# A change to a kernel

A Trainium2 kernel in raw Bass. Each change is traced through the code before it is run; then its result is given, and at the end why.

## The inputs

From the reference program:

~~~python
kernel_name = 'mk_adj_resnorm_d1_adj_r2_fb550d'
_drawn_inputs = setup_inputs
def setup_inputs(seed: int=0):
    np.random.seed(seed)
    _w = jnp.asarray
    def _rec_inputs():
        import jax
        import jax.numpy as jnp
        _gk = jax.random.key(seed)
        x = 7.22e-05 + 1 * jax.random.normal(jax.random.fold_in(_gk, 1), (2048, 512), jnp.float32)
        _w = (1.0 + jnp.arange(2048, dtype=jnp.float32)) ** (-0.5)
        _w = _w / _w.mean()
        _pij = jnp.clip(0.000976562 * _w[:, None] * _w[None, :], 0.0, 1.0)
        _a = jax.random.uniform(jax.random.fold_in(_gk, 2), (2048, 2048)) < _pij
        _a = jnp.logical_or(_a, jnp.swapaxes(_a, -1, -2))
        _a = jnp.logical_or(_a, jnp.eye(2048, dtype=bool))
        _af = _a.astype(jnp.float32)
        _d = jnp.maximum(_af.sum(-1), 1.0) ** (-0.5)
        _af = _af * _d[..., :, None] * _d[..., None, :]
        adj = _af
        return (x, adj)
    x, adj = _rec_inputs()
    def _L0_gnn_setup():
        import jax, jax.numpy as jnp
        import numpy as np
        N = 4096
        D = 512
        def adjacent_mat(adj):
            adj = adj + jnp.eye(adj.shape[0], dtype=adj.dtype)
            deg = jnp.sum(adj, axis=1)
            dinv = jnp.where(deg > 0, deg ** (-0.5), 0.0).astype(adj.dtype)
            return dinv[:, None] * adj * dinv[None, :]
        key = jax.random.key(seed)
        k1, k2 = jax.random.split(key)
        x = jax.random.normal(k1, (N, D), dtype=jnp.float32)
        Coefficient2 = 1e-08 * jnp.ones((N, N), dtype=jnp.float32)
        A = jax.random.uniform(k2, (N, N), dtype=jnp.float32)
        return {'x': x, 'Coefficient2': Coefficient2, 'A': A}
    _L0_gnn_all = _L0_gnn_setup()
    _L0_gnn_in = {k: v for k, v in _L0_gnn_all.items() if k in ()}
    del _L0_gnn_all
    return {'x': x, 'adj': adj}
def setup_inputs(seed=0):
    import zlib
    import numpy as np
    out = dict(_drawn_inputs(seed))
    spreads = {}
    factors = {}
    for name, (base, spread) in spreads.items():
        noise = np.random.default_rng([zlib.crc32(name.encode()), seed]).standard_normal(out[name].shape)
        drawn = base * np.exp(spread * noise) if base else spread * noise
        out[name] = jnp.asarray(drawn.astype(out[name].dtype))
    for name, factor in factors.items():
        out[name] = (out[name] * factor).astype(out[name].dtype)
    return out
~~~

## The kernel

This version passes the check below.

~~~python
def build(nc, x, adj, out):
    from contextlib import ExitStack
    import concourse.bass as bass
    from concourse import mybir
    F32, F32R = mybir.dt.float32, mybir.dt.float32r
    ALU = mybir.AluOpType
    ACT = mybir.ActivationFunctionType
    AXIS = mybir.AxisListType
    P = 128
    N, D = x.shape
    NB = N // P
    G = 4
    NR = NB - G
    CB = 4
    NC = NB // CB
    S = 32
    NS = P // S
    SLOTS = 6
    KEPT = 4
    F = 4
    PANEL = NB * P * F
    LOT = G * P * F
    EPS = 1e-5
    TINY = 1e-30
    REST = [3, 2, 1] + list(range(NR - 1, G - 1, -1))
    MADE = list(range(NR, NB)) + [0] + REST
    GROUPS = [3, 0, 2, 1]
    a_rows = adj.rearrange("(b p) (n c) -> b p n c", p=P, c=P)
    a_cols = adj.rearrange("(k p) (m c) -> m p k c", p=P, c=P)
    a_strips = adj.rearrange("(m q u) (g s c) -> m s q u g c", u=NS, q=S, s=NS, c=P)
    x_rows = x.rearrange("(b p) d -> b p d", p=P)
    out_rows = out.rearrange("(b p) d -> b p d", p=P)
    ctx = ExitStack()
    with ctx:
        place = [1152]
        def at(name, shape, dt, offset):
            return nc.alloc_sbuf_tensor_at(name, shape, dt, offset=offset)
        def room(size):
            offset = place[0]
            place[0] += -(-size // 32) * 32
            return offset
        def sb(name, shape, dt):
            size = F
            for n in shape[1:]:
                size *= n
            return at(name, shape, dt, room(size))
        def sem(name):
            return ctx.enter_context(nc.semaphore(name))
        u_hi = sb("u_hi", [P, NB, D], F32R)
        u_lo_at = room(NB * D * F)
        u_lo = at("u_lo", [P, NB, D], F32R, u_lo_at)
        u_x = at("u_x", [P, NB, D], F32, u_lo_at)
        store_at = room((NR - 1) * PANEL)
        store = at("store", [P, NR - 1, NB, P], F32, store_at)
        store_lo = at("store_lo", [P, NR - 1, NB, P], F32R, store_at)
        w_hi_at = room(2 * PANEL)
        w_hi = at("w_hi", [P, 2, NB, P], F32R, w_hi_at)
        early_at = place[0]
        col_slots = [sb(f"col_slot{j}", [P, NB - 2 - j, P], F32) for j in range(3)]
        c0_at = room(PANEL)
        c0 = at("c0", [P, NB, P], F32, c0_at)
        c0_lo = at("c0_lo", [P, NB, P], F32R, c0_at)
        col_acc = sb("col_acc", [P, NB - 1, P], F32)
        lots_at = room(KEPT * 2 * LOT)
        lots_s, lots_r = [[at(f"lots_{name}{j}", [P, n, 2, G, P], dt, where) for j, (n, where) in
                           enumerate(((KEPT, lots_at), (SLOTS - KEPT, w_hi_at + PANEL)))]
                          for name, dt in (("s", F32), ("r", F32R))]
        w_next = at("w_next", [P, NB, P], F32R, early_at)
        x_res = at("x_res", [P, 2, D], F32, early_at)
        y_out = at("y_out", [P, 2, D], F32, early_at + 2 * D * F)
        z3_at = early_at + PANEL
        z0_at = z3_at + 2 * CB * D * F
        z_raw_at = z0_at + 2 * CB * D * F
        z_raw = at("z_raw", [P, 2, 2, D], F32R, z_raw_at)
        assert z_raw_at + 2 * 2 * D * F <= place[0]
        def panel_at(p):
            return store_at + (p - 1) * PANEL
        z = {g: at(f"z{g}", [P, 2, CB, D], F32R, where) for g, where in
             ((3, z3_at), (0, z0_at), (2, panel_at(2)), (1, panel_at(10)))}
        strips = [at(f"strips{j}", [P, NS, NC, P], F32, panel_at(p)) for j, p in enumerate((1, 9))]
        turned = [at(f"turned{j}", [P, NB, P], F32, panel_at(p)) for j, p in enumerate((8, 7))]
        w2_lo = [at(f"w2_lo{j}", [P, NB, P], F32R, panel_at(p)) for j, p in enumerate((6, 5))]
        ident = sb("ident", [P, P], F32)
        ident2 = sb("ident2", [P, P], F32)
        ones = sb("ones", [P, 1], F32)
        mhalf = sb("mhalf", [P, 1], F32)
        part_sum = sb("part_sum", [P, NB, 5], F32)
        row_sum = sb("row_sum", [P, NB], F32)
        deg = sb("deg", [P, NB], F32)
        deg_pos = sb("deg_pos", [P, NB], F32)
        deg_safe = sb("deg_safe", [P, NB], F32)
        deg_pow = sb("deg_pow", [P, NB], F32)
        dinv = sb("dinv", [P, NB], F32)
        dinv_half = sb("dinv_half", [P, NB], F32)
        stats = sb("stats", [P, 2, 6], F32)
        mean_var = sb("mean_var", [P, 2, 2], F32)
        var_eps = sb("var_eps", [P, 2], F32)
        rstd = sb("rstd", [P, 2], F32)
        ps = ctx.enter_context(nc.psum_tensor("ps", [P, 8, CB * P], F32))
        acc_last = [ps[:, m] for m in range(G)]
        acc_first = ps[:, G]
        csum = ps[:, G + 1]
        tp = [ps[:, n].rearrange("p (b c) -> p b c", c=P) for n in (G + 2, G + 3)]
        parked = [ps[:, m].rearrange("p (b c) -> p b c", c=P) for m in range(G)]
        acc_rest = [ps[:, G + 3], csum, ps[:, G + 2], ps[:, 0]]
        acc2 = [ps[:, 1], ps[:, 2]]
        s_const = sem("constants_made")
        s_ident = sem("ident_made")
        s_in = [sem(f"step_loaded{k}") for k in range(NB)]
        s_in0 = [sem(f"step0_half_loaded{h}") for h in range(2)]
        s_x = [sem(f"x_loaded{k}") for k in range(NB)]
        s_tc = sem("cols_transposed")
        s_add = sem("row_chunk_added")
        s_c0 = sem("col0_chunk_added")
        s_d0 = sem("col0_diag_added")
        s_diag = sem("store_diag_added")
        s_diagl = sem("lot_diag_added")
        s_tm = sem("row_mirrored_in_psum")
        s_mir = sem("mirror_stored")
        s_mhi = sem("corner_hi_ready")
        s_mlo = sem("corner_lo_ready")
        s_near = sem("next_col_acc_made")
        s_ca = sem("last_col_acc_made")
        s_cb = sem("col_acc_made")
        s_ones = sem("col_sum_in_psum")
        s_rsum = sem("row_summed")
        s_deg = sem("deg_made")
        s_safe = sem("deg_safe_made")
        s_pos = sem("deg_pos_made")
        s_pow = sem("deg_pow_made")
        s_dinv = sem("dinv_made")
        s_dhalf = sem("dinv_half_made")
        s_uh = sem("u_hi_ready")
        s_ul = sem("u_lo_ready")
        s_whi = sem("lot_hi_ready")
        s_wlo = sem("lot_lo_ready")
        s_p0hi = sem("panel0_hi_ready")
        s_p0lo = sem("panel0_lo_ready")
        s_prod = sem("step_multiplied")
        s_hi = sem("rest_hi_ready")
        s_lo = sem("rest_lo_ready")
        s_mm = sem("rest_panel_done")
        s_zh = sem("z_hi_ready")
        s_zl = sem("z_lo_ready")
        s_zstrip = [sem(f"z_in_strips{j}") for j in range(2)]
        s_row2 = [sem(f"strips_loaded{j}") for j in range(2)]
        s_at = sem("strips_turned")
        s_hi2 = sem("hi2_ready")
        s_lo2 = sem("lo2_ready")
        s_mm2 = sem("panel2_done")
        s_xres = [sem(f"xres_loaded{j}") for j in range(2)]
        s_res = sem("residual_added")
        s_stat = sem("stats_made")
        s_var = sem("var_made")
        s_veps = sem("var_eps_made")
        s_rstd = sem("rstd_made")
        s_y = sem("y_normalised")
        s_out = [sem(f"out_stored{j}") for j in range(2)]
        block = ctx.enter_context(nc.Block())
        def slot_of(k):
            return KEPT + k if k < SLOTS - KEPT else k % KEPT
        def lot(k, lots, part):
            j = slot_of(k)
            return lots[0][:, j, part] if j < KEPT else lots[1][:, j - KEPT, part]
        def lot_sum(k):
            return lot(k, lots_s, 0)
        def lot_lo(k):
            return lot(k, lots_r, 0)
        def lot_hi(k):
            return lot(k, lots_r, 1)
        def row(k, b0, b1):
            if b1 == 1:
                return c0[:, 0:1]
            if b0 >= NR:
                return lot_sum(k)[:, b0 - NR:b1 - NR]
            return store[:, b0 - 1:b1 - 1, k]
        def col(k, b0, b1):
            return c0[:, b0:b1] if k == 0 else col_slots[(k - 1) % 3][:, b0 - k - 1:b1 - k - 1]
        def chunks_of(k):
            if k == 0:
                return [(0, 1), (1, 5), (5, 9), (9, NR), (NR, NB)]
            return [(b, min(b + CB, NR)) for b in range(k, NR, CB)] + [(max(k, NR), NB)]
        def chunk_at(k):
            return sum(len(chunks_of(j)) for j in range(k))
        def mirrors_of(k):
            return [(i, max(b0, k + 1), b1) for i, (b0, b1) in enumerate(chunks_of(k)) if b1 > k + 1]
        def mirror_at(k):
            return sum(len(mirrors_of(j)) for j in range(1, min(k, NR)))
        MIRRORS = mirror_at(NR)
        FIRST = chunks_of(0)[1:]
        FIRST = [(0, FIRST[0][1])] + FIRST[1:]
        def first_group(k):
            return next(n for n, (b0, b1) in enumerate(FIRST) if b0 <= k < b1)
        def near_chunk(k):
            return chunk_at(k) + next(i for i, (b0, b1) in enumerate(chunks_of(k)) if b0 <= k + 1 < b1) + 1
        def last_part(k):
            return (max(k + 2, NR), NB) if k + 2 < NB else None
        def main_part(k):
            return (k + 2, NR) if k + 2 < NR else None
        def last_parts(k):
            return sum(last_part(j) is not None for j in range(k))
        def main_parts(k):
            return sum(main_part(j) is not None for j in range(k))
        def hi_of(n):
            return w_next if n == 1 else w_hi[:, (n + 1) % 2 if n == 0 else n % 2]
        def w_hi2(j):
            return w_hi[:, 1 - j]
        def place_of(m):
            return S * (m % CB), m // CB
        def z_before(n):
            return 64 * (n // 2)
        @block.sync
        def _(sp):
            def load_first():
                h = 9
                sp.dma_start(c0[:, 1:h], a_cols[0, :, 1:h]).then_inc(s_in0[0], 16)
                sp.dma_start(c0[:, 0:1], a_rows[0, :, 0:1]).then_inc(s_in0[0], 16)
                sp.dma_start(store[:, 0:h - 1, 0], a_rows[0, :, 1:h]).then_inc(s_in0[0], 16)
                sp.dma_start(c0[:, h:NB], a_cols[0, :, h:NB]).then_inc(s_in0[1], 16)
                sp.dma_start(store[:, h - 1:NR - 1, 0], a_rows[0, :, h:NR]).then_inc(s_in0[1], 16)
                sp.dma_start(lot_sum(0), a_rows[0, :, NR:NB]).then_inc(s_in0[1], 16)
                sp.dma_start(u_x[:, 0], x_rows[0]).then_inc(s_x[0], 16)
            def load_step(k):
                if k < NR:
                    sp.dma_start(store[:, k - 1:NR - 1, k], a_rows[k, :, k:NR]).then_inc(s_in[k], 16)
                if k < NB - 1:
                    if k > 3:
                        sp.wait_ge(s_tc, chunk_at(k - 2))
                    sp.dma_start(col(k, k + 1, NB), a_cols[k, :, k + 1:NB]).then_inc(s_in[k], 16)
                if k >= SLOTS:
                    sp.wait_ge(s_prod, k - KEPT + 1)
                b = max(k, NR)
                sp.dma_start(lot_sum(k)[:, b - NR:G], a_rows[k, :, b:NB]).then_inc(s_in[k], 16)
                sp.dma_start(u_x[:, k], x_rows[k]).then_inc(s_x[k], 16)
            def z_to_strips(n):
                part, g = place_of(MADE[n])
                sp.wait_ge(s_zl, n + 1)
                for t in (0, 2, 1, 3):
                    sp.dma_start(z[g][part:part + S, :, t].bitcast(F32),
                                 z_raw[S * t:S * t + S, n % 2].bitcast(F32)).then_inc(s_zstrip[n % 2], 16)
            def load_strips(q, j):
                for s in (0, 2, 1, 3):
                    sp.dma_start(strips[j][S * s:S * s + S], a_strips[q, s]).then_inc(s_row2[j], 16)
            load_first()
            for k in range(1, NB):
                load_step(k)
            for n in range(NB):
                z_to_strips(n)
                if n == 7:
                    sp.wait_ge(s_mm, 3)
                    load_strips(0, 0)
                if n == 10:
                    sp.wait_ge(s_mm, 6)
                    load_strips(1, 1)
                if n == 12:
                    for j in range(2):
                        sp.dma_start(x_res[:, j], x_rows[j]).then_inc(s_xres[j], 16)
            def next_panel(q, j):
                sp.wait_ge(s_at, NC * (q + 1))
                load_strips(q + 2, j)
                sp.wait_ge(s_res, q + 1)
                sp.dma_start(x_res[:, j], x_rows[q + 2]).then_inc(s_xres[j], 16)
                store_out(q, j)
            def store_out(q, j):
                sp.wait_ge(s_y, q + 1)
                sp.dma_start(out_rows[q], y_out[:, j]).then_inc(s_out[j], 16)
            with sp.Fori(0, NB // 2 - 1) as i:
                for j in range(2):
                    next_panel(2 * i + j, j)
            for j in range(2):
                store_out(NB - 2 + j, j)
            for j in range(2):
                sp.wait_ge(s_out[j], 16 * (NB // 2))
        @block.gpsimd
        def _(pool):
            nc.gpsimd.memset(ones[:], 1.0).then_inc(s_const, 1)
            nc.gpsimd.memset(ident[:], 0.0).then_inc(s_const, 1)
            nc.gpsimd.memset(ident2[:], 0.0).then_inc(s_const, 1)
            nc.gpsimd.memset(mhalf[:], -0.5).then_inc(s_const, 1)
            nc.gpsimd.memset(col_acc[:], 0.0).then_inc(s_const, 1)
            pool.wait_ge(s_const, 5)
            for t, v in ((ident, 1.0), (ident2, 2.0)):
                nc.gpsimd.affine_select(out=t[:], in_=t[:], compare_op=ALU.not_equal, fill=v, base=0,
                                        pattern=[[-1, P]], channel_multiplier=1).then_inc(s_ident, 1)
            pool.wait_ge(s_ident, 2)
            def accumulate(k, b0, b1, signal):
                nc.gpsimd.tensor_tensor(col_acc[:, b0 - 1:b1 - 1], col_acc[:, b0 - 1:b1 - 1], row(k, b0, b1),
                                        ALU.add).then_inc(signal, 1)
            def invert_root(k):
                pool.wait_ge(s_safe, k + 1)
                nc.gpsimd.tensor_tensor(deg_pow[:, k:k + 1], deg_safe[:, k:k + 1], mhalf[:],
                                        ALU.pow).then_inc(s_pow, 1)
                pool.wait_ge(s_pow, k + 1)
                pool.wait_ge(s_pos, k + 1)
                nc.gpsimd.tensor_tensor(dinv[:, k:k + 1], deg_pow[:, k:k + 1], deg_pos[:, k:k + 1],
                                        ALU.mult).then_inc(s_dinv, 1)
            for k in range(NB):
                if k < NB - 1:
                    if k >= 1:
                        pool.wait_ge(s_ca, last_parts(k))
                        pool.wait_ge(s_cb, main_parts(k))
                    pool.wait_ge(s_add, near_chunk(k))
                    accumulate(k, k + 1, k + 2, s_near)
                if last_part(k):
                    pool.wait_ge(s_add, chunk_at(k + 1))
                    accumulate(k, *last_part(k), s_ca)
                invert_root(k)
                if main_part(k):
                    accumulate(k, *main_part(k), s_cb)
                if 1 <= k < NR:
                    diag = store[:, k - 1, k]
                    nc.gpsimd.tensor_tensor(diag, diag, ident2[:], ALU.add).then_inc(s_diag, 1)
            def rstd_of(q, j):
                pool.wait_ge(s_veps, q + 1)
                nc.gpsimd.tensor_tensor(rstd[:, j:j + 1], var_eps[:, j:j + 1], mhalf[:], ALU.pow).then_inc(s_rstd, 1)
            with pool.Fori(0, NB // 2) as i:
                for j in range(2):
                    rstd_of(2 * i + j, j)
        @block.tensor
        def _(pe):
            def passes(out_, hi, lo, mov_hi, mov_lo, first, last):
                nc.tensor.matmul(out_, hi, mov_hi, start=first, stop=False)
                nc.tensor.matmul(out_, hi, mov_lo, start=False, stop=False)
                return nc.tensor.matmul(out_, lo, mov_hi, start=False, stop=last)
            def first_step():
                for i, (b0, b1) in enumerate(chunks_of(0)):
                    if i in (0, 3):
                        pe.wait_ge(s_in0[i // 3], 48)
                    if i >= 2:
                        pe.wait_ge(s_add, i - 1)
                    for b in range(b0, b1):
                        if i:
                            nc.tensor.transpose(parked[i - 1][:, b - b0], row(0, b, b + 1)[:, 0], ident[:])
                    for b in range(b0, b1):
                        last = nc.tensor.transpose(tp[i % 2][:, b - b0], c0[:, b], ident[:])
                    last.then_inc(s_tc, 1)
            def transpose_cols(k, i, b0, b1):
                pe.wait_ge(s_add, chunk_at(k) + i)
                if k > NR + 1:
                    pe.wait_ge(s_mlo, k - 1 - NR)
                for b in range(b0, b1):
                    src = row(k, b, b + 1) if b == k else col(k, b, b + 1)
                    last = nc.tensor.transpose(tp[0][:, b - b0], src[:, 0], ident[:])
                last.then_inc(s_tc, 1)
            def mirror(k, n, i, b0, b1):
                pe.wait_ge(s_add, chunk_at(k) + i + 1)
                if n:
                    pe.wait_ge(s_mir, n)
                for b in range(b0, b1):
                    last = nc.tensor.transpose(tp[1][:, b - b0], row(k, b, b + 1)[:, 0], ident[:])
                last.then_inc(s_tm, 1)
            def mirror_corner(k):
                pe.wait_ge(s_diagl, k - NR + 1)
                pe.wait_ge(s_add, chunk_at(k + 2))
                for b in range(k + 1, NB):
                    last = nc.tensor.transpose(tp[0][:, b - k - 1], row(k, b, b + 1)[:, 0], ident[:])
                last.then_inc(s_tm, 1)
            def col_sums(k):
                pe.wait_ge(s_near, k)
                pe.wait_ge(s_deg, k)
                nc.tensor.matmul(csum[:, k:k + 1], col_acc[:, k - 1], ones[:], start=True, stop=True).then_inc(s_ones, 1)
            def multiply_unit(k, m):
                if m == 0:
                    pe.wait_ge(s_ul, k + 1)
                    pe.wait_ge(s_wlo, k + 1)
                    if k == 0:
                        pe.wait_ge(s_c0, len(FIRST))
                    if k > NR:
                        pe.wait_ge(s_mlo, k - NR)
                if m < G:
                    last = passes(acc_last[m], lot_hi(k)[:, m], lot_lo(k)[:, m], u_hi[:, k], u_lo[:, k],
                                  k == 0, k == NB - 1)
                else:
                    pe.wait_ge(s_p0lo, first_group(k) + 1)
                    last = passes(acc_first, w_hi[:, 0, k], c0_lo[:, k], u_hi[:, k], u_lo[:, k],
                                  k == 0, k == NB - 1)
                    last.then_inc(s_prod, 1)
            def multiply_rest(n, tiles):
                p = REST[n]
                for t in tiles:
                    if n == 0 and t == 0:
                        pe.wait_ge(s_mir, MIRRORS)
                    if t % CB == 0:
                        pe.wait_ge(s_lo, NC * n + t // CB + 1)
                    last = passes(acc_rest[n % 4], hi_of(n)[:, t], store_lo[:, p - 1, t], u_hi[:, t], u_lo[:, t],
                                  t == 0, t == NB - 1)
                if t == NB - 1:
                    last.then_inc(s_mm, 1)
            pe.wait_ge(s_ident, 2)
            first_step()
            for k in range(1, NB):
                cols_left = list(enumerate(chunks_of(k)))
                mirrors_left = [(mirror_at(k - 1) + n, m) for n, m in enumerate(mirrors_of(k - 1))] if 2 <= k <= NR else []
                units_left = list(range(G + 1)) if k >= 2 else []
                pe.wait_ge(s_in[k], 16 * ((k < NR) + (k < NB - 1) + 1))
                summed = False
                while cols_left or mirrors_left or units_left:
                    if cols_left:
                        i, (b0, b1) = cols_left.pop(0)
                        transpose_cols(k, i, b0, b1)
                    if mirrors_left:
                        n, (i, b0, b1) = mirrors_left.pop(0)
                        mirror(k - 1, n, i, b0, b1)
                    if units_left:
                        multiply_unit(k - 2, units_left.pop(0))
                    if not summed:
                        col_sums(k)
                        summed = True
                if k > NR:
                    multiply_rest(0, range(CB * (k - NR - 1), CB * (k - NR)))
                    mirror_corner(k - 1)
            for m in range(G + 1):
                multiply_unit(NB - 2, m)
            multiply_rest(0, range(CB * (NB - NR - 1), NB - 2))
            for m in range(G + 1):
                multiply_unit(NB - 1, m)
            multiply_rest(0, range(NB - 2, NB))
            for n in range(1, len(REST)):
                if n == 2:
                    pe.wait_ge(s_mlo, G - 1)
                elif n > 2:
                    pe.wait_ge(s_zl, n + 2 if n > 3 else 1)
                multiply_rest(n, range(NB))
            def multiply2(q, j, ready=lambda i: None):
                for i, g in enumerate(GROUPS):
                    ready(i)
                    pe.wait_ge(s_lo2, NC * q + i + 1)
                    for t in range(CB):
                        last = passes(acc2[j], w_hi2(j)[:, CB * g + t], w2_lo[j][:, CB * g + t],
                                      z[g][:, 0, t], z[g][:, 1, t],
                                      i == 0 and t == 0, i == NC - 1 and t == CB - 1)
                last.then_inc(s_mm2, 1)
            def z_ready(i):
                for j in range(2):
                    pe.wait_ge(s_zstrip[j], 128 * (i + 1))
            multiply2(0, 0, z_ready)
            multiply2(1, 1)
            with pe.Fori(1, NB // 2) as i:
                for j in range(2):
                    q = 2 * i + j
                    pe.wait_ge(s_res, q - 1)
                    multiply2(q, j)
        @block.scalar
        def _(act):
            def lot_high(k):
                if k < NR:
                    act.wait_ge(s_add, chunk_at(k + 1))
                else:
                    act.wait_ge(s_diagl, k - NR + 1)
                b = max(k, NR) - NR
                nc.scalar.activation(lot_hi(k)[:, b:G], lot_sum(k)[:, b:G], ACT.Copy).then_inc(s_whi, 1)
            def store_mirrors(k):
                for n, (i, b0, b1) in enumerate(mirrors_of(k)):
                    act.wait_ge(s_tm, mirror_at(k) + n + 1)
                    nc.scalar.activation(store[:, k - 1, b0:b1], tp[1][:, 0:b1 - b0], ACT.Copy).then_inc(s_mir, 1)
            def corner_high(k):
                act.wait_ge(s_tm, MIRRORS + k - NR + 1)
                act.wait_ge(s_prod, NB - KEPT)
                j = slot_of(k + 1)
                nc.scalar.activation(lots_r[0][:, j:j + NB - 1 - k, 1, k - NR], tp[0][:, 0:NB - 1 - k],
                                     ACT.Copy).then_inc(s_mhi, 1)
            def first_high(n):
                act.wait_ge(s_c0, n + 1)
                if n == 0:
                    act.wait_ge(s_d0, 1)
                b0, b1 = FIRST[n]
                nc.scalar.activation(w_hi[:, 0, b0:b1], c0[:, b0:b1], ACT.Copy).then_inc(s_p0hi, 1)
            def u_high(k):
                act.wait_ge(s_x[k], 16)
                act.wait_ge(s_dinv, k + 1)
                nc.scalar.activation(u_hi[:, k], u_x[:, k], ACT.Copy, scale=dinv[:, k:k + 1]).then_inc(s_uh, 1)
            def rest_high(n, cs=range(NC)):
                if n == 0:
                    act.wait_ge(s_prod, SLOTS - KEPT)
                elif n == 1:
                    act.wait_ge(s_tc, chunk_at(NB))
                elif n == 2:
                    act.wait_ge(s_prod, NB)
                else:
                    act.wait_ge(s_mm, n - 1 if n > 3 else 1)
                act.wait_ge(s_mir, mirror_at(REST[0] + 1) if n == 0 else MIRRORS)
                act.wait_ge(s_diag, REST[0] if n == 0 else NR - 1)
                for c in cs:
                    nc.scalar.activation(hi_of(n)[:, CB * c:CB * c + CB], store[:, REST[n] - 1, CB * c:CB * c + CB],
                                         ACT.Copy).then_inc(s_hi, 1)
            def z_high(n, src):
                m = MADE[n]
                if n >= 2:
                    act.wait_ge(s_zstrip[n % 2], z_before(n))
                nc.scalar.activation(z_raw[:, n % 2, 0], src, ACT.Copy, scale=dinv_half[:, m:m + 1]).then_inc(s_zh, 1)
            def z_rest(n):
                act.wait_ge(s_mm, n + 1)
                z_high(G + 1 + n, acc_rest[n % 4])
            for k in range(NB):
                if 1 <= k - 1 < NR:
                    store_mirrors(k - 1)
                if k >= 1:
                    u_high(k - 1)
                if k > NR:
                    corner_high(k - 1)
                lot_high(k)
                if k < len(FIRST):
                    first_high(k)
                if NR - NC <= k < NR:
                    rest_high(0, range(k - NR + NC, k - NR + NC + 1))
            u_high(NB - 1)
            rest_high(1)
            act.wait_ge(s_prod, NB)
            act.wait_ge(s_dhalf, 1)
            z_high(0, acc_last[0])
            z_high(1, acc_last[1])
            rest_high(2)
            z_high(2, acc_last[2])
            z_high(3, acc_last[3])
            z_high(4, acc_first)
            z_rest(0)
            rest_high(3)
            z_rest(1)
            for n in range(2, len(REST) - 2):
                z_rest(n)
                rest_high(n + 2)
            def high2(q, j):
                act.wait_ge(s_mm2, q - 1)
                high2_chunks(q, j)
            def high2_chunks(q, j):
                for i, g in enumerate(GROUPS):
                    act.wait_ge(s_at, NC * q + i + 1)
                    nc.scalar.activation(w_hi2(j)[:, CB * g:CB * g + CB], turned[j][:, CB * g:CB * g + CB],
                                         ACT.Copy).then_inc(s_hi2, 1)
            z_rest(len(REST) - 2)
            high2_chunks(0, 0)
            z_rest(len(REST) - 1)
            high2_chunks(1, 1)
            with act.Fori(1, NB // 2) as i:
                for j in range(2):
                    high2(2 * i + j, j)
        @block.vector
        def _(dve):
            def add_chunk(k, i, b0, b1):
                dve.wait_ge(s_tc, chunk_at(k) + i + 1)
                w = row(k, b0, b1)
                bank = tp[i % 2 if k == 0 else 0]
                nc.vector.scalar_tensor_tensor(w, bank[:, 0:b1 - b0], 1.0, w, ALU.mult, ALU.add,
                                               accum_out=part_sum[:, k, i:i + 1]).then_inc(s_add, 1)
            def degrees(k):
                n = len(chunks_of(k))
                dve.wait_ge(s_add, chunk_at(k + 1))
                if n > 1:
                    nc.vector.tensor_reduce(row_sum[:, k:k + 1], part_sum[:, k, 0:n], AXIS.X, ALU.add).then_inc(s_rsum, 1)
                else:
                    nc.vector.tensor_scalar(row_sum[:, k:k + 1], part_sum[:, k, 0:1], 1.0, None, ALU.mult).then_inc(s_rsum, 1)
                dve.wait_ge(s_rsum, k + 1)
                if k == 0:
                    nc.vector.tensor_scalar(deg[:, 0:1], row_sum[:, 0:1], 0.5, None, ALU.mult).then_inc(s_deg, 1)
                else:
                    dve.wait_ge(s_ones, k)
                    nc.vector.tensor_scalar(deg[:, k:k + 1], csum[:, k:k + 1], row_sum[:, k:k + 1], 0.5, ALU.add,
                                            ALU.mult).then_inc(s_deg, 1)
                dve.wait_ge(s_deg, k + 1)
                nc.vector.tensor_scalar(deg_safe[:, k:k + 1], deg[:, k:k + 1], 1.0, TINY, ALU.add,
                                        ALU.max).then_inc(s_safe, 1)
                nc.vector.tensor_scalar(deg_pos[:, k:k + 1], deg[:, k:k + 1], -1.0, None, ALU.is_gt).then_inc(s_pos, 1)
            def add_col0(n):
                b0, b1 = chunks_of(0)[n + 1]
                nc.vector.tensor_tensor(c0[:, b0:b1], parked[n][:, 0:b1 - b0], c0[:, b0:b1], ALU.add).then_inc(s_c0, 1)
            def first_low(n):
                dve.wait_ge(s_p0hi, n + 1)
                b0, b1 = FIRST[n]
                nc.vector.tensor_tensor(c0_lo[:, b0:b1], c0[:, b0:b1], w_hi[:, 0, b0:b1], ALU.subtract).then_inc(s_p0lo, 1)
            def lot_low(k):
                dve.wait_ge(s_whi, k + 1)
                dve.wait_ge(s_ca, last_parts(k + 1))
                dve.wait_ge(s_near, min(k + 1, NB - 1))
                if 1 <= k < NR:
                    dve.wait_ge(s_tm, mirror_at(k + 1))
                elif NR <= k < NB - 1:
                    dve.wait_ge(s_tm, MIRRORS + k - NR + 1)
                b = max(k, NR) - NR
                nc.vector.tensor_tensor(lot_lo(k)[:, b:G], lot_sum(k)[:, b:G], lot_hi(k)[:, b:G],
                                        ALU.subtract).then_inc(s_wlo, 1)
            def corner_low(k):
                dve.wait_ge(s_mhi, k - NR + 1)
                j = slot_of(k + 1)
                slots = slice(j, j + NB - 1 - k)
                nc.vector.tensor_tensor(lots_r[0][:, slots, 0, k - NR], tp[0][:, 0:NB - 1 - k],
                                        lots_r[0][:, slots, 1, k - NR], ALU.subtract).then_inc(s_mlo, 1)
            def u_low(k):
                dve.wait_ge(s_uh, k + 1)
                nc.vector.scalar_tensor_tensor(u_lo[:, k], u_x[:, k], dinv[:, k:k + 1], u_hi[:, k],
                                               ALU.mult, ALU.subtract).then_inc(s_ul, 1)
            def rest_low(n, cs=range(NC)):
                dve.wait_ge(s_cb, main_parts(REST[0] if n == 0 else NB))
                dve.wait_ge(s_near, REST[0] if n == 0 else NB - 1)
                for c in cs:
                    dve.wait_ge(s_hi, NC * n + c + 1)
                    tiles = slice(CB * c, CB * c + CB)
                    nc.vector.tensor_tensor(store_lo[:, REST[n] - 1, tiles], store[:, REST[n] - 1, tiles],
                                            hi_of(n)[:, tiles], ALU.subtract).then_inc(s_lo, 1)
            def z_low(n, src):
                m = MADE[n]
                dve.wait_ge(s_zh, n + 1)
                nc.vector.scalar_tensor_tensor(z_raw[:, n % 2, 1], src, dinv_half[:, m:m + 1], z_raw[:, n % 2, 0],
                                               ALU.mult, ALU.subtract).then_inc(s_zl, 1)
            dve.wait_ge(s_ident, 2)
            for k in range(NB):
                for i, (b0, b1) in enumerate(chunks_of(k)):
                    add_chunk(k, i, b0, b1)
                degrees(k)
                if k == 0:
                    nc.vector.tensor_tensor(c0[:, 0], c0[:, 0], ident2[:], ALU.add).then_inc(s_d0, 1)
                    for n in range(len(FIRST)):
                        add_col0(n)
                if k >= NR:
                    diag = lot_sum(k)[:, k - NR]
                    nc.vector.tensor_tensor(diag, diag, ident2[:], ALU.add).then_inc(s_diagl, 1)
                if k > NR:
                    corner_low(k - 1)
                if k >= 1:
                    lot_low(k - 1)
                    u_low(k - 1)
                    if k - 1 < len(FIRST):
                        first_low(k - 1)
                if NR - NC <= k < NR:
                    rest_low(0, range(k - NR + NC, k - NR + NC + 1))
            lot_low(NB - 1)
            u_low(NB - 1)
            nc.vector.tensor_scalar(dinv_half[:], dinv[:], 0.5, None, ALU.mult).then_inc(s_dhalf, 1)
            rest_low(1)
            z_low(0, acc_last[0])
            z_low(1, acc_last[1])
            rest_low(2)
            z_low(2, acc_last[2])
            z_low(3, acc_last[3])
            z_low(4, acc_first)
            def z_rest(n):
                z_low(G + 1 + n, acc_rest[n % 4])
            def turn(q, i, j):
                g = GROUPS[i]
                nc.vector.transpose(turned[j][:, CB * g:CB * g + CB].rearrange("p t (q u) -> p u t q", u=NS),
                                    strips[j][:, :, g].rearrange("p u (t b) -> p u t b", b=S)).then_inc(s_at, 1)
            def low2(q, i, j):
                dve.wait_ge(s_hi2, NC * q + i + 1)
                tiles = slice(CB * GROUPS[i], CB * GROUPS[i] + CB)
                nc.vector.tensor_tensor(w2_lo[j][:, tiles], turned[j][:, tiles], w_hi2(j)[:, tiles],
                                        ALU.subtract).then_inc(s_lo2, 1)
            z_rest(0)
            rest_low(3)
            z_rest(1)
            for n in range(2, len(REST) - 2):
                z_rest(n)
                rest_low(n + 2)
                if n >= len(REST) - 4:
                    q = n - (len(REST) - 4)
                    dve.wait_ge(s_row2[q], 64)
                    dve.wait_ge(s_mm, n + 1)
                    for i in range(NC):
                        turn(q, i, q)
            z_rest(len(REST) - 2)
            for i in range(NC):
                low2(0, i, 0)
            z_rest(len(REST) - 1)
            for i in range(NC):
                low2(1, i, 1)
            def panel2(q, i, j):
                dve.wait_ge(s_row2[j], 64 * i + 64)
                dve.wait_ge(s_lo2, NC * (q - 1))
                turn(q, 0, j)
                dve.wait_ge(s_mm2, q - 1)
                for c in range(1, NC):
                    turn(q, c, j)
                    low2(q, c - 1, j)
                low2(q, NC - 1, j)
            def finish(q, i, j, again):
                dve.wait_ge(s_xres[j], 16 * i + 16)
                if again:
                    dve.wait_ge(s_out[j], 16 * i)
                dve.wait_ge(s_mm2, q + 1)
                nc.vector.tensor_tensor(y_out[:, j], acc2[j], x_res[:, j], ALU.add).then_inc(s_res, 1)
                dve.wait_ge(s_res, q + 1)
                nc.vector.bn_stats(stats[:, j], y_out[:, j]).then_inc(s_stat, 1)
                dve.wait_ge(s_ident, 2)
                dve.wait_ge(s_stat, q + 1)
                nc.vector.bn_aggr(mean_var[:, j], stats[:, j]).then_inc(s_var, 1)
                dve.wait_ge(s_var, q + 1)
                nc.vector.tensor_scalar(var_eps[:, j:j + 1], mean_var[:, j, 1:2], EPS, None,
                                        ALU.add).then_inc(s_veps, 1)
                dve.wait_ge(s_rstd, q + 1)
                nc.vector.tensor_scalar(y_out[:, j], y_out[:, j], mean_var[:, j, 0:1], rstd[:, j:j + 1],
                                        ALU.subtract, ALU.mult).then_inc(s_y, 1)
            finish(0, 0, 0, False)
            panel2(2, 1, 0)
            finish(1, 0, 1, False)
            with dve.Fori(1, NB // 2 - 1) as i:
                for j in range(2):
                    q = 2 * i + j
                    panel2(q + 1, i + j, 1 - j)
                    finish(q, i, j, True)
            panel2(NB - 1, NB // 2 - 1, 1)
            finish(NB - 2, NB // 2 - 1, 0, True)
            finish(NB - 1, NB // 2 - 1, 1, True)
def kernel(x, adj):
    import numpy as np
    import concourse.bacc as bacc
    from concourse import mybir
    from concourse.bass_utils import run_bass_kernel_spmd
    nc = bacc.Bacc("TRN2", target_bir_lowering=False, num_devices=1, dynamic_dma_scratch_size=1024)
    arrays = {"x": np.ascontiguousarray(x), "adj": np.ascontiguousarray(adj)}
    aps = [nc.dram_tensor(n, a.shape, mybir.dt.float32, kind="ExternalInput").ap() for n, a in arrays.items()]
    out = nc.dram_tensor("out", arrays["x"].shape, mybir.dt.float32, kind="ExternalOutput").ap()
    build(nc, *aps, out)
    return run_bass_kernel_spmd(nc, [arrays], core_ids=[0]).results[0]["out"]
~~~

## The check

Each version is built for the chip and then run in the instruction-level simulator with its race detector on. The run must end, and the outputs must be finite and agree with the reference within bounds. A version can fail by a data race, a semaphore race, a deadlock, NaN or inf, wrong values, a read of memory that it has not written, or a refusal by the build. The simulator fills memory that was never written with NaN and refuses most reads of bytes that still belong to an earlier tile. The race detector takes semaphore waits and drains, with what follows from them, as order. Queue order serves between TensorE's matmuls and transposes, except in the row-tile case below; on another engine it does not order a compute instruction's write after an earlier compute instruction's read, whatever the distance. It also counts as data races, when nothing orders them, two engines on one PSUM bank and 32-partition quadrant, reads included; two matmuls from different row tiles of one tiling mode into one bank and quadrant; and two Pool instructions in which different Q7 cores both read or both write the same 16 partitions, the cores being counted from each operand's start partition. A wait on an engine's compute instruction covers its earlier compute instructions. Most reads of SBUF or PSUM bytes last written under another tensor's name are refused, padding included.

## Change 1, to the kernel above

~~~diff
--- before.py
+++ after.py
@@ -183,7 +183,8 @@
         def chunk_at(k):
             return sum(len(chunks_of(j)) for j in range(k))
         def mirrors_of(k):
-            return [(i, max(b0, k + 1), b1) for i, (b0, b1) in enumerate(chunks_of(k)) if b1 > k + 1]
+            parts = [(i, max(b0, k + 1), b1) for i, (b0, b1) in enumerate(chunks_of(k)) if b1 > k + 1]
+            return parts[-1:] + parts[:-1]
         def mirror_at(k):
             return sum(len(mirrors_of(j)) for j in range(1, min(k, NR)))
         MIRRORS = mirror_at(NR)
@@ -201,6 +202,12 @@
             return sum(last_part(j) is not None for j in range(k))
         def main_parts(k):
             return sum(main_part(j) is not None for j in range(k))
+        def done_by(k):
+            if k < 2 or k >= NR:
+                return (G + 1) * max(k, 0)
+            return (G + 1) * k - 3
+        def bank_of(k, i):
+            return i % 2 if k < 2 else 0
         def hi_of(n):
             return w_next if n == 1 else w_hi[:, (n + 1) % 2 if n == 0 else n % 2]
         def w_hi2(j):
@@ -301,10 +308,9 @@
                         pool.wait_ge(s_cb, main_parts(k))
                     pool.wait_ge(s_add, near_chunk(k))
                     accumulate(k, k + 1, k + 2, s_near)
+                invert_root(k)
                 if last_part(k):
-                    pool.wait_ge(s_add, chunk_at(k + 1))
                     accumulate(k, *last_part(k), s_ca)
-                invert_root(k)
                 if main_part(k):
                     accumulate(k, *main_part(k), s_cb)
                 if 1 <= k < NR:
@@ -335,12 +341,12 @@
                         last = nc.tensor.transpose(tp[i % 2][:, b - b0], c0[:, b], ident[:])
                     last.then_inc(s_tc, 1)
             def transpose_cols(k, i, b0, b1):
-                pe.wait_ge(s_add, chunk_at(k) + i)
+                pe.wait_ge(s_add, chunk_at(k) + i - (k == 1 and i > 0))
                 if k > NR + 1:
                     pe.wait_ge(s_mlo, k - 1 - NR)
                 for b in range(b0, b1):
                     src = row(k, b, b + 1) if b == k else col(k, b, b + 1)
-                    last = nc.tensor.transpose(tp[0][:, b - b0], src[:, 0], ident[:])
+                    last = nc.tensor.transpose(tp[bank_of(k, i)][:, b - b0], src[:, 0], ident[:])
                 last.then_inc(s_tc, 1)
             def mirror(k, n, i, b0, b1):
                 pe.wait_ge(s_add, chunk_at(k) + i + 1)
@@ -388,12 +394,21 @@
                     last.then_inc(s_mm, 1)
             pe.wait_ge(s_ident, 2)
             first_step()
+            units = [(j, m) for j in range(NB) for m in range(G + 1)]
             for k in range(1, NB):
                 cols_left = list(enumerate(chunks_of(k)))
                 mirrors_left = [(mirror_at(k - 1) + n, m) for n, m in enumerate(mirrors_of(k - 1))] if 2 <= k <= NR else []
-                units_left = list(range(G + 1)) if k >= 2 else []
+                units_left = units[done_by(k - 1):done_by(k)]
                 pe.wait_ge(s_in[k], 16 * ((k < NR) + (k < NB - 1) + 1))
-                summed = False
+                if k > NR:
+                    t = CB * (k - NR - 1)
+                    cols_left = []
+                    transpose_cols(k, 0, *chunks_of(k)[0])
+                    col_sums(k)
+                    multiply_rest(0, [t])
+                    mirror_corner(k - 1)
+                    multiply_rest(0, range(t + 1, t + CB))
+                first = k <= NR
                 while cols_left or mirrors_left or units_left:
                     if cols_left:
                         i, (b0, b1) = cols_left.pop(0)
@@ -401,20 +416,15 @@
                     if mirrors_left:
                         n, (i, b0, b1) = mirrors_left.pop(0)
                         mirror(k - 1, n, i, b0, b1)
-                    if units_left:
-                        multiply_unit(k - 2, units_left.pop(0))
-                    if not summed:
+                    if units_left and (units_left[0][0] < k - 1 or not cols_left and not mirrors_left):
+                        multiply_unit(*units_left.pop(0))
+                    if first:
                         col_sums(k)
-                        summed = True
-                if k > NR:
-                    multiply_rest(0, range(CB * (k - NR - 1), CB * (k - NR)))
-                    mirror_corner(k - 1)
-            for m in range(G + 1):
-                multiply_unit(NB - 2, m)
-            multiply_rest(0, range(CB * (NB - NR - 1), NB - 2))
-            for m in range(G + 1):
-                multiply_unit(NB - 1, m)
-            multiply_rest(0, range(NB - 2, NB))
+                        first = False
+            multiply_rest(0, range(CB * (NB - NR - 1), NB - 1))
+            for unit in units[done_by(NB - 1):]:
+                multiply_unit(*unit)
+            multiply_rest(0, range(NB - 1, NB))
             for n in range(1, len(REST)):
                 if n == 2:
                     pe.wait_ge(s_mlo, G - 1)
@@ -449,8 +459,8 @@
                     act.wait_ge(s_diagl, k - NR + 1)
                 b = max(k, NR) - NR
                 nc.scalar.activation(lot_hi(k)[:, b:G], lot_sum(k)[:, b:G], ACT.Copy).then_inc(s_whi, 1)
-            def store_mirrors(k):
-                for n, (i, b0, b1) in enumerate(mirrors_of(k)):
+            def store_mirrors(k, n0, n1):
+                for n, (i, b0, b1) in list(enumerate(mirrors_of(k)))[n0:n1]:
                     act.wait_ge(s_tm, mirror_at(k) + n + 1)
                     nc.scalar.activation(store[:, k - 1, b0:b1], tp[1][:, 0:b1 - b0], ACT.Copy).then_inc(s_mir, 1)
             def corner_high(k):
@@ -493,17 +503,20 @@
                 z_high(G + 1 + n, acc_rest[n % 4])
             for k in range(NB):
                 if 1 <= k - 1 < NR:
-                    store_mirrors(k - 1)
-                if k >= 1:
+                    store_mirrors(k - 1, 0, 1)
+                if 1 <= k <= NR:
                     u_high(k - 1)
+                if 1 <= k - 1 < NR:
+                    store_mirrors(k - 1, 1, NC)
                 if k > NR:
                     corner_high(k - 1)
                 lot_high(k)
+                if k >= NR:
+                    u_high(k)
                 if k < len(FIRST):
                     first_high(k)
                 if NR - NC <= k < NR:
                     rest_high(0, range(k - NR + NC, k - NR + NC + 1))
-            u_high(NB - 1)
             rest_high(1)
             act.wait_ge(s_prod, NB)
             act.wait_ge(s_dhalf, 1)
@@ -539,7 +552,7 @@
             def add_chunk(k, i, b0, b1):
                 dve.wait_ge(s_tc, chunk_at(k) + i + 1)
                 w = row(k, b0, b1)
-                bank = tp[i % 2 if k == 0 else 0]
+                bank = tp[bank_of(k, i)]
                 nc.vector.scalar_tensor_tensor(w, bank[:, 0:b1 - b0], 1.0, w, ALU.mult, ALU.add,
                                                accum_out=part_sum[:, k, i:i + 1]).then_inc(s_add, 1)
             def degrees(k):
@@ -572,7 +585,7 @@
                 dve.wait_ge(s_ca, last_parts(k + 1))
                 dve.wait_ge(s_near, min(k + 1, NB - 1))
                 if 1 <= k < NR:
-                    dve.wait_ge(s_tm, mirror_at(k + 1))
+                    dve.wait_ge(s_tm, mirror_at(k) + 1)
                 elif NR <= k < NB - 1:
                     dve.wait_ge(s_tm, MIRRORS + k - NR + 1)
                 b = max(k, NR) - NR
@@ -603,8 +616,13 @@
                                                ALU.mult, ALU.subtract).then_inc(s_zl, 1)
             dve.wait_ge(s_ident, 2)
             for k in range(NB):
+                n = len(chunks_of(k))
                 for i, (b0, b1) in enumerate(chunks_of(k)):
                     add_chunk(k, i, b0, b1)
+                    if 1 <= k < NR and i == min(1, n - 2):
+                        lot_low(k - 1)
+                    if 1 <= k < NR and i == min(2, n - 2):
+                        u_low(k - 1)
                 degrees(k)
                 if k == 0:
                     nc.vector.tensor_tensor(c0[:, 0], c0[:, 0], ident2[:], ALU.add).then_inc(s_d0, 1)
@@ -615,15 +633,17 @@
                     nc.vector.tensor_tensor(diag, diag, ident2[:], ALU.add).then_inc(s_diagl, 1)
                 if k > NR:
                     corner_low(k - 1)
-                if k >= 1:
+                if k >= NR:
                     lot_low(k - 1)
+                if k == NR:
                     u_low(k - 1)
-                    if k - 1 < len(FIRST):
-                        first_low(k - 1)
+                if k >= NR:
+                    u_low(k)
+                if 1 <= k <= len(FIRST):
+                    first_low(k - 1)
                 if NR - NC <= k < NR:
                     rest_low(0, range(k - NR + NC, k - NR + NC + 1))
             lot_low(NB - 1)
-            u_low(NB - 1)
             nc.vector.tensor_scalar(dinv_half[:], dinv[:], 0.5, None, ALU.mult).then_inc(s_dhalf, 1)
             rest_low(1)
             z_low(0, acc_last[0])
~~~

### Trace

1. The diff, hunk by hunk.
- `mirrors_of`: rotates the list so that the last chunk comes first. It fixes the order of `s_tm`, `s_mir` and bank 7 (`tp[1]`).
- `done_by`, `bank_of`: new schedule helpers, plain integers.
- Pool: `invert_root(k)` moves ahead of the last-part add, and its `s_add` wait goes.
- `transpose_cols`: step 1 alternates banks 6 and 7, with a looser `s_add` wait.
- PE main loop: units come from a flat list. For k > 12 the column transpose, column sum and corner come first.
- ACT: `store_mirrors` is split around `u_high`, and `u_high(k)` runs in its own step for k >= 12.
- DVE: `add_chunk` takes `bank_of`, `lot_low` gets a smaller `s_tm` wait, and `lot_low`/`u_low` move between chunks.

2. Counts. Chunks per step are 5,4,4,4,3,3,3,3,2,2,2,2,1,1,1,1. So `chunk_at` is 0,5,9,13,17,20,23,26,29,31,33,35,37,38,39,40,41. Mirrors for rows 1..11 are 4,4,4,3,3,3,3,2,2,2,1, so MIRRORS = 31. Row 11's only part is (12,16), because chunk (11,12) fails `b1 > k + 1`. The count is unchanged, and PE and ACT enumerate the same rotated list.

3. Does the smaller wait in `lot_low`, `s_tm >= mirror_at(k) + 1`, still cover every PE read of `lot_sum(k)`? For 1 <= k < 12 only the chunk (12,16) resolves to `lot_sum(k)` in `row`. That chunk is always last in `chunks_of`, so after the rotation it is mirror 0. The remaining mirrors read `store`. The column transposes of row k read only its diagonal from `row`, and that is in `store`. The new wait is exactly the needed one.

4. Pool's removed wait. Is the last-part read of `lot_sum(k)` still ordered after `add_chunk`? `invert_root` executes `pool.wait_ge(s_safe, k + 1)`. DVE increments `s_safe` after `dve.wait_ge(s_add, chunk_at(k + 1))` in `degrees`, so the order follows transitively. `col_acc` between successive last parts is covered, since near(k) waits `s_ca >= last_parts(k)` first. For k = 15 there is neither a near nor a last part.

Could Pool now stall? `degrees(k)` needs `s_ones >= k`. PE's `col_sums(k)` needs near(k-1), which lies in Pool's previous trip. There is no cycle.

5. Step 1 banks. Chunk 0 writes bank 6 after `s_add >= 5`. Chunk 1 writes bank 7 after 5, and step 0's chunk 3 was read by then. Chunk 2 writes bank 6 after 6, so (1,0) has been read. Chunk 3 writes bank 7 after 7, so (1,1) has been read. DVE uses the same `bank_of`. The first mirror in step 2 has no `s_mir` wait, but it waits `s_add >= 5 + 3 + 1 = 9`, so bank 7 is free. The Trainium skill (PSUM) makes two engines on one bank and quadrant a collision; here each bank is reused only after its reader's semaphore.

6. Unit list. `done_by(0..3)` is 0,5,7,12; `done_by(11)` is 52; 12 to 15 give 60,65,70,75. Step 1 takes (0,0..4). Step 2 takes (1,0),(1,1). Step 3 takes (1,2..4),(2,0),(2,1). Step 11 ends at (10,1). Step 12 takes (10,2..4),(11,0..4). Steps 13 to 15 take rows 12, 13 and 14, and the tail takes row 15. Every unit occurs once and in order, so `k == 0` starts and `k == NB - 1` stops are right.

7. Step 1 for deadlock. Units (0,m) run only after all four column chunks are issued. (0,0) waits `s_ul >= 1`, `s_wlo >= 1`, `s_c0 >= 4`. DVE runs `lot_low(0)` after chunk 1 and `u_low(0)` after chunk 2. They need `lot_high(0)`, Pool's last part of row 0 and `u_high(0)`, all of which depend only on step 0. (0,4) waits `s_p0lo >= 1`, from `first_low(0)` after `degrees(1)`, whose `s_ones` came in PE's first iteration. Does unit (0,0) overwrite `parked` bank 0 early? `s_c0 >= 4` closes that.

8. A middle trip, k = 8 (two column chunks, three mirrors of row 7). PE: transpose 0, mirror 0, (6,2), column sum, transpose 1, mirror 1, (6,3), mirror 2, (6,4), then (7,0),(7,1). DVE after chunk 0 runs `lot_low(7)`, needing `s_tm >= mirror_at(7) + 1 = 22`, which PE issues in its first iteration. That mirror waits `s_mir >= 21`, stored in ACT's step 7 before `lot_high(7)`. `u_low(7)` needs `u_high(7)`, which follows only ACT's first mirror store of row 7 and waits `s_x[7] >= 16` and `s_dinv >= 8`. DVE's `degrees(7)` already permits that.

For k = 2, mirror 2 waits `s_mir >= 2`, behind `u_high(1)`, which needs `s_dinv >= 2` from step 1. No loop forms. The slice `[1:NC]` reaches the last of the four mirrors.

9. Steps 12 and 13. At 12 PE issues the transpose, mirror 31 and the column sum before (11,0). DVE then does `degrees(12)`, the diagonal, `lot_low(11)`, `u_low(11)`, `u_low(12)`. ACT does store 31, `u_high(11)`, `lot_high(12)`, `u_high(12)`: the `s_uh` order is 12 then 13, as DVE waits.

At 13 `mirror_corner(12)` waits `s_diagl >= 1` and `s_add >= 39`, so bank 6 is free. `corner_high(12)` waits `s_tm >= 32` and `s_prod >= 12`, and row 11's units are already issued in step 12. Then `corner_low(12)`, `lot_low(12)` feed (12,0), which PE reaches after the corner. ACT's `lot_high(13)` needs `s_diagl >= 2`, which DVE issues before `corner_low(12)`. There is no cycle.

10. Steps 14, 15 and the tail. The transpose at 14 waits `s_mlo >= 1`, so both corner readers of bank 6 are done; at 15 it waits for 2. Unit (13,0) waits `s_mlo >= 1`, and (15,0) waits for 3. `multiply_rest(0, ...)` covers tiles 0-3, 4-7, 8-11, then 12-14, then 15. Is tile 14's `u_lo` ready? Unit (14,0) waited `s_ul >= 15`. Tile 15 follows (15,0) with 16. Tile 0 waits `s_mir >= 31` before taking bank 7. Tiles 4, 8 and 12 wait `s_lo` 2, 3 and 4, from DVE steps 9 to 11.

11. Slots and loads. A lot load k >= 6 waits `s_prod >= k - 3`. Unit k-4 now finishes by step k-2, so SP never waits on its own later load. `rest_high(0)` overwrites lot slots 4 and 5 after `s_prod >= 2`. `corner_high(12)` writes index 0 in slots 1 to 3 after `s_prod >= 12`, so rows 9 to 11 are finished there. The lot DMAs for 13 to 15 start at index 1 or later.

12. Same-engine order on DVE. The Trainium skill (VectorE) says the drain does not make a read after a write safe. `lot_low(k-1)` reads `lot_sum` written by DVE, but its `s_whi` wait follows ACT's `s_add` wait. `u_low` reads `u_hi` and `dinv` behind `s_uh`. The adjacent `add_chunk(k, ...)` touches row k and `part_sum[:, k]`, which are disjoint from both.

13. Weighing. No new tensor, shape or operand form appears, and every moved read has an ordering wait. The riskiest new access is the in-place `lot_low(k)` overwriting `lot_sum(k)` while later mirrors of row k are pending; the rotation `parts[-1:] + parts[:-1]` with `mirror_at(k) + 1` closes it. The forecast is a pass, with residual risk in the interlocking queues.

Verdict before the run: it passes the check (chance of passing: 91 in 100).

### Result

The version passed the check. It also gave the right result on a Trainium2 chip.

## Why change 1 passed

A near version deadlocked:

~~~text
DeadlockException: Deadlock detected!
simulate(): machine quiescent with 17 timeline(s) still parked — deadlock:
  Core 0: PE waits for DVE, DVE waits for PE.
  The program has branches, so an instruction said to be still to come may never run.
  Core 0: PE is stuck at I-1187 (Matmult, kernel.py:328): lot_lo_ready (Sem160) is 12 and must be >= 13. DVE I-2795 (TensorTensor, kernel.py:588) would add
~~~

From that version to this one:

~~~diff
--- before.py
+++ after.py
@@ -401,5 +401,13 @@
                 units_left = units[done_by(k - 1):done_by(k)]
                 pe.wait_ge(s_in[k], 16 * ((k < NR) + (k < NB - 1) + 1))
-                first = True
+                if k > NR:
+                    t = CB * (k - NR - 1)
+                    cols_left = []
+                    transpose_cols(k, 0, *chunks_of(k)[0])
+                    col_sums(k)
+                    multiply_rest(0, [t])
+                    mirror_corner(k - 1)
+                    multiply_rest(0, range(t + 1, t + CB))
+                first = k <= NR
                 while cols_left or mirrors_left or units_left:
                     if cols_left:
@@ -409,13 +417,9 @@
                         n, (i, b0, b1) = mirrors_left.pop(0)
                         mirror(k - 1, n, i, b0, b1)
-                    if units_left and (units_left[0][0] < k - 1 or k > NR or not cols_left and not mirrors_left):
+                    if units_left and (units_left[0][0] < k - 1 or not cols_left and not mirrors_left):
                         multiply_unit(*units_left.pop(0))
                     if first:
                         col_sums(k)
-                        if k > NR:
-                            mirror_corner(k - 1)
                         first = False
-                if k > NR:
-                    multiply_rest(0, range(CB * (k - NR - 1), CB * (k - NR)))
             multiply_rest(0, range(CB * (NB - NR - 1), NB - 1))
             for unit in units[done_by(NB - 1):]:
~~~

The easiest place to break was PE's order in the trips with `k > NR`. Unit (12,0) of trip 13 waits `s_wlo >= 13`. DVE issues `lot_low(12)` only after `degrees(13)`, which needs `s_ones >= 13` from `col_sums(13)`. After `corner_low(12)`, it also waits `s_tm >= MIRRORS + 1`, which is 32 and comes from `mirror_corner(12)`. Both PE instructions must therefore be queued ahead of that unit.

The passing code issues `transpose_cols`, `col_sums(k)`, one `multiply_rest` tile and `mirror_corner(k - 1)` before its `while` loop.

The near version had `k > NR or` in the unit condition. That clause decides nothing here, since a trip with `k > NR` has one column chunk, already popped, and no mirrors. What counts is that `multiply_unit` ran right after `transpose_cols`, and only then came the `if first:` block with the column sum and corner. The message shows `lot_lo_ready (Sem160) is 12 and must be >= 13`, with PE and DVE waiting on each other. The count 13 places PE at (12,0). DVE's own wait is not named; it is likely `s_ones >= 13`, the first one in its path. The rule is from the code: each engine meets its waits in queue order, so a wait may not precede, on its own engine, the instruction that leads to its increment.

Elsewhere `parts[-1:] + parts[:-1]` makes the `lot_sum(k)` mirror the first, which the reduced `s_tm` wait in `lot_low` needs.

The trace in hindsight. The forecast was right. Step 9 decided it: it puts the corner and `lot_low(12)` before "(12,0), which PE reaches after the corner", the order that the near version lacked. Step 13 instead names `lot_low`'s overwrite as the riskiest access; that risk is real and closed, but the deadlock lay nearer. Step 12 is false for some rows: "its s_whi wait follows ACT's s_add wait" holds for rows 0 to 11, while for rows 12 to 15 `lot_high` waits `s_diagl >= k - NR + 1`. The order still stands, since DVE signals `s_diagl` at the diagonal add. The chunk, mirror and unit counts recompute as stated. The pass settles the queue-interlock doubt in step 13. No step rested on left-out lines.

To carry over. When work is reordered on one engine's queue, follow each wait of the moved instruction back through the other engines, and check that no increment it needs comes from an instruction queued behind it on the same engine, especially in the last trips where the loop's shape changes.
